# A change to a kernel

A Trainium2 kernel in raw Bass. Each change is traced through the code before it is run; then its result is given, and at the end why.

## The inputs

The reference program's inputs, by name, type and shape:

~~~text
x: float32 [4, 512, 512]
ctx_512: float32 [4, 512, 128]
L0_xattn_W0: float32 [8, 128, 64]
L0_xattn_a_self0: float32 [8, 64]
L0_xattn_a_neigh0: float32 [8, 64]
L0_xattn_b0: float32 [8, 64]
L0_xattn_W1: float32 [8, 512, 64]
L0_xattn_a_self1: float32 [8, 64]
L0_xattn_a_neigh1: float32 [8, 64]
L0_xattn_b1: float32 [8, 64]
L0_ffn_Wr: float32 [512, 1]
L0_ffn_br: float32 [1]
L0_ffn_W1: float32 [512, 2048]
L0_ffn_b1: float32 [2048]
L0_ffn_W2: float32 [2048, 512]
L0_ffn_b2: float32 [512]
L1_xattn_Wq: float32 [2048, 512]
L1_xattn_w_kc_q: float32 [16, 128, 384]
L1_xattn_w_kc_kv: float32 [16, 128, 128]
L1_xattn_W_qr: float32 [16, 384, 64]
L1_xattn_W_kr: float32 [16, 128, 64]
L1_xattn_Wo: float32 [512, 2048]
L1_ffn_SU_ug: float32 [512]
L1_ffn_SU_dp: float32 [2048]
L1_ffn_Wscale_ug: float32 [4096]
L1_ffn_Wscale_dp: float32 [512]
L1_ffn_W_up: float32 [2048, 512]
L1_ffn_W_gate: float32 [2048, 512]
L1_ffn_W_down: float32 [512, 2048]
~~~

## The kernel

This version passes the check below. Parts that the changes do not touch are left out, as marked.

~~~python
from contextlib import ExitStack
import concourse.bass as bass
from concourse import mybir
ALU = mybir.AluOpType
ACT = mybir.ActivationFunctionType
AX = mybir.AxisListType
F32 = mybir.dt.float32
P = 128
B, N, D = 4, 512, 512
NT = N // P
T = B * NT
KD = D // P
# ... lines 13 to 24 left out
def layernorm_stats(dve, act, x_res, stats, mean_var, std, rstd, sems):
    stats_done, var_done, std_done, rstd_done = sems
    def on_vector(before=lambda t: None):
        for t in range(T):
            before(t)
            dve.bn_stats(stats[:, t, :], x_res[:, t, :]).then_inc(stats_done, 1)
        dve.wait_ge(stats_done, T)
        for t in range(T):
            dve.bn_aggr(mean_var[:, t, :], stats[:, t, :]).then_inc(stats_done, 1)
        dve.wait_ge(stats_done, 2 * T)
        dve.tensor_scalar(std[:, :], mean_var[:, :, 1], LN_EPS, None, ALU.add).then_inc(var_done, 1)
        dve.wait_ge(std_done, 1)
        dve.reciprocal(rstd[:, :], std[:, :]).then_inc(rstd_done, 1)
        dve.wait_ge(rstd_done, 1)
    def on_scalar():
        act.wait_ge(var_done, 1)
        act.activation(std[:, :], std[:, :], ACT.Sqrt).then_inc(std_done, 1)
    return on_vector, on_scalar
def gat_step(nc, sem, d, x_res, ident, ident_ready, ffn_w1, ffn_loaded):
    with ExitStack() as ctx:
        sb = lambda name, shape: ctx.enter_context(nc.sbuf_tensor(name, shape, F32))
        ps = lambda name, shape: ctx.enter_context(nc.psum_tensor(name, shape, F32))
        mean_var = sb("g_mean_var", [P, T, 2])
        std, rstd = sb("g_std", [P, T]), sb("g_rstd", [P, T])
        weights = [sb("g_w0", [P, 1, GH * GO]), sb("g_w1", [P, KD, GH * GO])]
        vectors = [sb("g_v0", [P, 1, 2 * GH]), sb("g_v1", [P, KD, 2 * GH])]
        a_rows = sb("g_a_rows", [P, 4, GH * GO])
        bias = sb("g_bias", [P, 2, GH * GO])
        ctx_in = sb("g_ctx_in", [P, B, N])
        ctx_t = sb("g_ctx_t", [P, 2, N])
        hidden_t = sb("g_hidden_t", [P, 2, GP, N])
        head_out, low = sb("g_head_out", [P, 2, NT, P]), sb("g_low", [P, N])
        mask = sb("g_mask", [P, 2, NT, N])
        row_min, mask_max = sb("g_row_min", [P, NT]), sb("g_mask_max", [P, NT])
        feat = sb("g_feat", [P, 2, NT, GH * GO])
        self_neigh = sb("g_self_neigh", [P, 2, NT, 2 * GH])
        self_part = sb("g_self_part", [P, 2, NT, GH])
        neigh_row = sb("g_neigh_row", [P, 2, N])
        NA, NE = 4, 5
        base = sb("g_base", [P, NA, N])
        expo = sb("g_expo", [P, NE, N])
        neg_max, sums, rsums = sb("g_neg_max", [P, 8]), sb("g_sums", [P, 2, NT, 2]), sb("g_rsums", [P, NT, 2])
        NS = 4
        probs_t = sb("g_probs_t", [P, NS, NT, P])
        product = low
        stats = head_out[:, 0, 0, 0:T * 6].rearrange("p (t s) -> p t s", t=T)
        neigh_ps = [ps(f"g_neigh_ps{i}", [P, N]) for i in range(2)]
# ... lines 72 to 78 stand in the diff
        mask_step, parts_ready = sem("g_mask_step"), sem("g_parts_ready")
        neigh_filled, row_ready, base_ready = sem("g_neigh_filled"), sem("g_row_ready"), sem("g_base_ready")
        relu_ready, expo_ready, exp_done = sem("g_relu_ready"), sem("g_expo_ready"), sem("g_exp_done")
        rsum_ready = sem("g_rsum_ready")
        turned, turn_free = sem("g_turned"), sem("g_turn_free")
        attn_done, out_free = sem("g_attn_done"), sem("g_out_free")
        low_ready, low_exp, elu_ready = sem("g_low_ready"), sem("g_low_exp"), sem("g_elu_ready")
        x_added = sem("g_x_added")
        SEGMENTS = [(0, 0), (0, 1), (1, 0), (1, 1)]
        SEG = GH * NT
        TILES = len(SEGMENTS) * SEG
        HEADS, PAIRS = TILES // NT, TILES // (2 * NT)
        MASK_STEPS = 4 * NT + 1
        LAG = NT
        DIVIDE, LOW_EXP, ELU = 13, 14, 15
        def extras(i):
            segment, step = i // SEG, i % SEG
            found = []
            if step in (16, 24) and SEGMENTS[segment][0] == 0:
                found.append(("pair", segment, (step - 16) // 8))
            if step in (0, 8) and segment and SEGMENTS[segment - 1][0] == 0:
                found.append(("pair", segment - 1, 2 + step // 8))
            if segment + 1 < len(SEGMENTS):
                if step == 13:
                    found.append(("self", segment + 1, 0))
                if step in (15, 19, 23, 27):
                    found.append(("feature", segment + 1, (step - 15) // 4))
            return found
        order = [("self", 0, 0)] + [("feature", 0, t) for t in range(NT)]
        for i in range(TILES):
            order += [("tile", i // SEG, i % SEG)] + extras(i)
        USES = len(order)
        assert USES % 2 == 0
        def use_of(*use):
            return order.index(use)
        butterflies = DownButterflies(sem, d["down_t"], d["down_turned"], a_rows, sb)
        block = ctx.enter_context(nc.Block())
# ... lines 116 to 125 stand in the diff
            butterflies.load_and_store(sp)
        @block.gpsimd
        def _(pool):
            pool.sem_inc(base_ready, 8)
            with pool.Fori(0, B // 2) as p:
                for i in range(TILES):
                    head, (layer, graph) = i // NT, SEGMENTS[i // SEG]
                    pool.wait_ge(row_ready, p * HEADS + head + 1)
                    pool.wait_ge(expo_ready, p * TILES + i + 1)
                    pool.tensor_tensor(base[:, i % NA, :], mask[:, graph, i % NT, :], neigh_row[:, head % 2, :],
                                       ALU.add).then_inc(base_ready, 1)
                    if i % (2 * NT) == 2 * NT - 1:
                        step = i // (2 * NT)
                        butterflies.step(pool, 2 * p + step // butterflies.STEPS, step % butterflies.STEPS)
        @block.tensor
        def _(pe):
            pe.sem_inc(attn_done, NS)
            pe.wait_ge(ident_ready, 16)
            pe.wait_ge(vectors_ready, 2 + 2 * KD)
            with pe.Fori(0, B // 2) as p:
                def turn(u, pieces, source_ready):
                    pe.wait_ge(turn_free, p * USES + u + 1)
                    pe.wait_ge(*source_ready)
                    for c, piece in enumerate(pieces):
                        last = pe.transpose(turn_ps[u % 2][:, c * P:(c + 1) * P], piece, ident[:, :])
                    last.then_inc(turned, 1)
                def source(segment, c, t):
                    layer, graph = SEGMENTS[segment]
                    at = slice(t * P, (t + 1) * P)
                    return ctx_t[:, graph, at] if layer == 0 else hidden_t[:, graph, c, at]
# ... lines 156 to 225 left out
        def _(act):
            act.sem_inc(relu_ready, 8)
            for i, name in enumerate(("a_self0", "a_neigh0", "a_self1", "a_neigh1")):
                act.dma_start(a_rows[:, i, :], d[name].rearrange("h o -> (h o)").partition_broadcast(P)
                              ).then_inc(w_loaded, 16)
            act.dma_start(weights[0][:, 0, :], d["W0"]).then_inc(w_loaded, 16)
            act.dma_start(weights[1][:, :, :], d["W1"]).then_inc(w_loaded, 16)
            for i, name in enumerate(("b0", "b1")):
                act.dma_start(bias[:, i, :], d[name].rearrange("h o -> (h o)").partition_broadcast(P)
                              ).then_inc(w_loaded, 16)
            layernorm_stats(None, act, x_res, stats, mean_var, std, rstd, ln_sems)[1]()
            with act.Fori(0, B // 2) as p:
                def neighbour_row(head):
                    act.wait_ge(neigh_filled, p * HEADS + head + 1)
                    act.wait_ge(base_ready, p * TILES + NT * head + NT)
                    act.activation(neigh_row[:, head % 2, :], neigh_ps[head % 2][:, :], ACT.Copy, scale=SLOPE
                                   ).then_inc(row_ready, 1)
                neighbour_row(0)
                for i in range(TILES - SEG + LOW_EXP + 3 * 8 + 1):
                    if i < TILES:
                        segment, head, t = i // SEG, i // NT, i % NT
                        if i % SEG == 0:
                            act.wait_ge(parts_ready, p * len(SEGMENTS) + segment + 1)
                        act.wait_ge(expo_ready, p * TILES + i - 2 + 1 + NA)
                        act.activation(relu_ps[i % 2][:, :], neigh_ps[head % 2][:, :], ACT.Relu,
                                       bias=self_part[:, segment % 2, t, head % GH:head % GH + 1], scale=1.0 - SLOPE
                                       ).then_inc(relu_ready, 1)
                    if 1 <= i <= TILES:
                        n = i - 1
                        act.wait_ge(expo_ready, p * TILES + n + 1 + NA)
                        act.activation(expo[:, n % NE, :], expo[:, n % NE, :], ACT.Exp,
                                       bias=neg_max[:, n % 8:n % 8 + 1], scale=-1.0,
                                       accum_out=sums[:, n // 8 % 2, n % NT, n // NT % 2:n // NT % 2 + 1]
                                       ).then_inc(exp_done, 1)
                    if i % NT == 2 and i // NT + 1 < HEADS:
                        neighbour_row(i // NT + 1)
                    if i >= LOW_EXP and (i - LOW_EXP) % 8 == 0:
                        act.wait_ge(low_ready, p * PAIRS + (i - LOW_EXP) // 8 + 1)
                        act.activation(low[:, :], low[:, :], ACT.Exp).then_inc(low_exp, 1)
        @block.vector
        def _(dve):
            dve.sem_inc(expo_ready, NA)
# ... lines 268 to 274 stand in the diff
                    for side in range(2):
                        if n_products:
                            dve.wait_ge(vectors_ready, n_products)
                        dve.tensor_tensor(product[:, :], weights[layer][:, c, :], a_rows[:, 2 * layer + side, :],
                                          ALU.mult).then_inc(product_done, 1)
                        n_products += 1
                        dve.wait_ge(product_done, n_products)
                        dve.tensor_reduce(vectors[layer][:, c, side * GH:(side + 1) * GH],
# ... lines 283 to 289 stand in the diff
                    tile = lambda t: bass.ds(p * 2 * NT + graph * NT + t, 1)
                    own = mask[:, graph, :, :]
                    def normed(t):
                        dve.tensor_scalar(own[:, t, :], x_res[:, tile(t), :].rearrange("p a c -> p (a c)"),
                                          mean_var[:, tile(t), 0], rstd[:, tile(t)], ALU.subtract, ALU.mult
                                          ).then_inc(mask_step, 1)
                    def complement(t):
                        dve.wait_ge(mask_step, first + NT)
                        dve.tensor_scalar(own[:, t, :], own[:, t, :], -1.0, 1.0, ALU.mult, ALU.add
                                          ).then_inc(mask_step, 1)
                    def smallest(t):
                        dve.wait_ge(mask_step, first + 2 * NT)
                        dve.tensor_reduce(row_min[:, t:t + 1], own[:, t, :], AX.X, ALU.min).then_inc(mask_step, 1)
                    def scaled(t):
                        if t == 0:
                            dve.wait_ge(mask_step, first + 3 * NT)
                            dve.tensor_scalar(mask_max[:, :], row_min[:, :], MASK_VAL, None, ALU.mult
                                              ).then_inc(mask_step, 1)
                            dve.wait_ge(mask_step, first + 3 * NT + 1)
                        dve.tensor_scalar(own[:, t, :], own[:, t, :], MASK_VAL, mask_max[:, t:t + 1],
                                          ALU.mult, ALU.subtract).then_inc(mask_step, 1)
                    return [(step, t) for step in (normed, complement, smallest, scaled) for t in range(NT)]
                def self_copy(segment):
                    u = use_of("self", segment, 0)
                    dve.wait_ge(turned, p * USES + u + 1)
                    columns = turn_ps[u % 2][:, 0:NT * 2 * GH].rearrange("p (t h) -> p t h", t=NT)
                    dve.tensor_scalar(self_part[:, segment % 2, :, :], columns[:, :, 0:GH], 1.0 - SLOPE, None,
                                      ALU.mult).then_inc(parts_ready, 1)
                    dve.tensor_copy(self_neigh[:, segment % 2, :, :], columns).then_inc(turn_free, 1)
# ... lines 319 to 345 left out
                def elu(pair):
# ... lines 347 to 350 left out
                    if layer == 1:
                        q = pair % GP
                        x_part = x_res[:, bass.ds(p * 2 * NT + graph * NT, NT), q * P:(q + 1) * P]
# ... lines 354 to 356 left out
                dve.tensor_copy(ctx_t[:, :, :], ctx_in[:, bass.ds(2 * p, 2), :]).then_inc(ctx_ready, 1)
# ... lines 358 to 468 left out
def routed_ffn_step(nc, sem, d, x_res, ident, ffn_w1, ffn_loaded, down_mixed):
    with ExitStack() as ctx:
        sb = lambda name, shape: ctx.enter_context(nc.sbuf_tensor(name, shape, F32))
# ... lines 472 to 474 left out
        stats, mean_var = sb("r_stats", [P, T, 6]), sb("r_mean_var", [P, T, 2])
        std, rstd = sb("r_std", [P, T]), sb("r_rstd", [P, T])
        wr_row, b2_row = sb("r_wr_row", [P, D]), sb("r_b2_row", [P, D])
        br, b1 = sb("r_br", [P, 1]), sb("r_b1", [P, KH])
        before, not_before = sb("r_before", [P, NT, N]), sb("r_not_before", [P, NT, N])
# ... lines 480 to 488 left out
        expo, weight = sb("r_expo", [P, PT]), sb("r_weight", [P, T])
        total, rtotal = sb("r_total", [P, 2]), sb("r_rtotal", [P, 2])
        onehot, onehot_t = sb("r_onehot", [P, PT, P]), sb("r_onehot_t", [P, T, P])
# ... lines 492 to 501 left out
        ln_sems = [sem("r_stats_done"), sem("r_var_done"), sem("r_std_done"), sem("r_rstd_done")]
# ... lines 503 to 524 left out
        def _(pool):
            for pair in range(2):
                for i in range(PT):
                    pool.wait_ge(y_ready, pair * PT + i + 1)
                    tile = pair * PT + i
                    pool.tensor_tensor(x_res[:, tile, :], x_res[:, tile, :], y[:, i, :], ALU.add
# ... lines 531 to 534 left out
        def _(pe):
# ... lines 536 to 585 left out
            for tile in range(T):
# ... lines 587 to 592 left out
        def _(act):
            layernorm_stats(None, act, x_res, stats, mean_var, std, rstd, ln_sems)[1]()
# ... lines 595 to 610 left out
        def _(dve):
            layernorm_stats(dve, None, x_res, stats, mean_var, std, rstd, ln_sems)[0]()
            dve.wait_ge(loaded, 16 * LOADS)
            for pair in range(2):
# ... lines 615 to 617 left out
                for i in range(PT):
                    tile = pair * PT + i
                    dve.tensor_scalar(y[:, i, :], x_res[:, tile, :], mean_var[:, tile, 0:1], rstd[:, tile:tile + 1],
# ... lines 621 to 669 left out
                for g in range(2):
                    at = (2 * pair + g) * NT
                    w = dve.tensor_scalar(weight[:, at:at + NT], expo[:, g * NT:(g + 1) * NT], rtotal[:, g:g + 1],
                                          None, ALU.mult)
                w.then_inc(total_step, 1)
                dve.wait_ge(gathered, pair + 1)
                dve.tensor_copy(fx_t[:, :, pair * P:(pair + 1) * P],
                                fx_ps[:, :].rearrange("p (c r) -> p c r", c=KD)).then_inc(fx_copied, 1)
                for half in range(2):
                    dve.wait_ge(turned, 2 * pair + half + 1)
                    at = pair * PT + half * NT
                    dve.tensor_copy(onehot_t[:, at:at + NT, :], turn_ps[half][:, :].rearrange(
                        "p (t n) -> p t n", t=NT)).then_inc(turn_copied, 1)
            for r in range(2):
                dve.wait_ge(out_filled, r + 1)
                dve.tensor_tensor(picks_out[:, r, :], row_ps[r][:, :], b2_row[:, :], ALU.add).then_inc(out_ready, 1)
            dve.wait_ge(total_step, 8)
            dve.wait_ge(y_added, T)
            for tile in range(T):
                dve.wait_ge(scattered, tile + 1)
                dve.scalar_tensor_tensor(x_res[:, tile, :], turn_ps[tile % 2][:, :], weight[:, tile:tile + 1],
                                         x_res[:, tile, :], ALU.mult, ALU.add).then_inc(x_updated, 1)
def cross_attention_step(nc, sem, d, x_res, ident):
    with ExitStack() as outer:
        F32R = mybir.dt.float32r
        HIGH, LOW = 0, 1
        keep = lambda name, shape, dt=F32: outer.enter_context(nc.sbuf_tensor(name, shape, dt))
        XP = XH // 2
        q_w = keep("x_q_w", [P, KD, XH * XR])
# ... lines 699 to 704 stand in the diff
            KC = DCQ // P
            wq = sb("x_wq", [P, 2, XH, P])
# ... lines 707 to 717 stand in the diff
            o_high, o_low = sem("x_o_high_done"), sem("x_o_low_done")
            block = ctx.enter_context(nc.Block())
            AP_, QP, OP = 2, KD * 2, XH
            wo_v = d["wo"]
            LOADS = 7
            @block.sync
            def _(sp):
                sp.dma_start(kcq_t[:, :, :, :], d["kcq"]).then_inc(a_loaded, 16)
                sp.dma_start(wqr[:, :, :, :], d["wqr"]).then_inc(a_loaded, 16)
                def load_q(c):
                    sp.dma_start(wq[:, c % 2, :, :], d["wq"][:, :, c * P:(c + 1) * P]).then_inc(q_loaded[c % 2], 16)
                def load_o(n):
                    at = 4 * (n % 2)
                    sp.dma_start(wo_t[:, at:at + 4, :], wo_v[:, 4 * n:4 * n + 4, :]).then_inc(o_loaded[n % 2], 16)
                load_q(0)
                load_q(1)
                sp.wait_ge(filled, AP_)
                load_o(0)
                for c in range(2, KD):
                    sp.wait_ge(filled, AP_ + 2 * (c - 1))
                    load_q(c)
                load_o(1)
                for n in range(2, XH // 4):
                    sp.wait_ge(filled, AP_ + QP + 4 * (n - 1))
                    load_o(n)
            @block.gpsimd
            def _(pool):
                steps = 0
                def step(ins):
# ... lines 747 to 750 left out
                pool.wait_ge(ctx_loaded, 16 * LOADS)
# ... lines 752 to 756 left out
            def _(pe):
# ... lines 758 to 769 left out
                                             start=(c == 0), stop=(c == KC - 1))
                    last.then_inc(filled, 1)
                    use += 1
                pe.wait_ge(copied, AP_)
                for c in range(KD):
                    pe.wait_ge(q_loaded[c % 2], 16 * (c // 2 + 1))
                    for half in range(2):
                        out = begin()
                        for i in range(8):
                            h = half * 8 + i
                            last = pe.matmul(out[:, i * XR:(i + 1) * XR], wq[:, c % 2, h, :],
                                             latent[:, h, :], start=True, stop=True)
                        last.then_inc(filled, 1)
                        use += 1
                pe.wait_ge(ctx_loaded, 16 * LOADS)
                for h in range(XH):
                    out = begin()
                    pe.wait_ge(o_loaded[h // 4 % 2], 16 * (h // 8 + 1))
                    if h >= 4:
                        pe.wait_ge(o_low, h - 3)
                    pe.matmul(out[:, :], kckv[:, h, :], wo_t[:, h % 8, :], start=True, stop=True).then_inc(filled, 1)
                    use += 1
            @block.scalar
            def _(act):
                H = F_IN // 2
                ctx_t_v = d["ctx_t"].rearrange("b f n -> f b n")
                for dst, src in ((kv_t[:, :, :], ctx_t_v), (swapped_t[0:H, :, :], ctx_t_v[H:F_IN]),
                                 (swapped_t[H:F_IN, :, :], ctx_t_v[0:H]), (cos_t[:, :], d["cos_t"]),
                                 (sin_t[:, :], d["sin_t"]),
# ... lines 799 to 810 stand in the diff
                    dve.tensor_copy(latent[:, half * 8:(half + 1) * 8, :], mm_ps[use % 4][:, :].rearrange(
                        "p (h r) -> p h r", h=8)).then_inc(copied, 1)
                    use += 1
                for c in range(KD):
                    for half in range(2):
                        dve.wait_ge(filled, use + 1)
                        dve.tensor_copy(q_w[:, c, half * N:(half + 1) * N], mm_ps[use % 4][:, :]).then_inc(copied, 1)
                        use += 1
                for h in range(XH):
                    dve.wait_ge(o_high, h + 1)
                    dve.tensor_tensor(o_split[LOW][:, h, :], mm_ps[use % 4][:, :],
                                      o_split[HIGH][:, h, :].bitcast(F32), ALU.subtract).then_inc(o_low, 1)
                    use += 1
# ... lines 824 to 831 stand in the diff
            kv_now = sb("x_kv_now", [P, N])
            kv_split = [sb("x_kv_high", [P, NT, F_IN], F32R), sb("x_kv_low", [P, NT, F_IN], F32R)]
            kq_split = [sb("x_kq_high", [P, 2, 2, N], F32R), sb("x_kq_low", [P, 2, 2, N], F32R)]
            neg_max, sums, rsums = sb("x_neg_max", [P, 8]), sb("x_sums", [P, 8]), sb("x_rsums", [P, 8])
            probs_split = [sb("x_probs_high", [P, 2, NT, N], F32R), sb("x_probs_low", [P, 2, NT, N], F32R)]
            LS = 3
            latent_split = [sb("x_latent_high", [P, LS, N], F32R), sb("x_latent_low", [P, LS, N], F32R)]
            score_ps = [ps(f"x_score_ps{i}", [P, N]) for i in range(2)]
            turn_ps = [ps(f"x_turn_ps{i}", [P, N]) for i in range(2)]
# ... lines 841 to 847 stand in the diff
            kq_high = sem("x_kq_high")
            scored, max_ready, exp_done = sem("x_scored"), sem("x_max_ready"), sem("x_exp_done")
            rsum_ready, probs_ready = sem("x_rsum_ready"), sem("x_probs_ready")
            latent_filled, latent_high, latent_free = sem("x_latent_filled"), sem("x_latent_high"), sem("x_latent_free")
            out_filled, out_free = sem("x_out_filled"), sem("x_out_free")
            TILES = XH * NT
            PT = 2 * NT
            USES = NT + TILES
            KQ = 2 * XP
            OUTS = XP * NT
            LU = 1 + XH
            OUT_STEPS = (2, 3, 5, 6)
            LAG = 3
            STEPS = TILES + 2 * NT
            def output_at(i):
                pair, step = i // PT - 2, i % PT
                return (pair, OUT_STEPS.index(step)) if pair >= 0 and step in OUT_STEPS else None
            def keys_at(i):
                if i == 0:
                    return 1
                return (i // PT + 2) if i % PT == PT - 1 and i // PT + 2 < XP else None
            block = ctx.enter_context(nc.Block())
            @block.tensor
            def _(pe):
                def turn_y(b, t):
                    pe.wait_ge(turn_free, b * USES + t + 1)
                    pe.wait_ge(y_ready, b * NT + t + 1)
                    for c in range(KD):
                        last = pe.transpose(turn_ps[t % 2][:, c * P:(c + 1) * P], expo[:, t, c * P:(c + 1) * P],
# ... lines 877 to 895 left out
                def graph(b, final):
# ... lines 897 to 900 left out
                    for i in range(STEPS):
# ... lines 902 to 939 left out
                        if output_at(i):
                            output(b, *output_at(i))
# ... lines 942 to 962 left out
            def _(act):
# ... lines 964 to 967 left out
                def graph(b, final):
                    act.wait_ge(turned, b * USES + NT)
                    act.wait_ge(latent_filled, b * LU + 1 + 2)
                    act.activation(kv_split[HIGH][:, :, :], latent_ps[:, :].rearrange("p (k f) -> p k f", k=NT),
                                   ACT.Copy).then_inc(latent_high, 1)
                    for i in range(STEPS):
                        if i < TILES:
                            act.wait_ge(max_ready, b * TILES + i + 1)
                            act.activation(expo[:, i % NE, :], score_ps[i % 2][:, :], ACT.Exp,
                                           bias=neg_max[:, i % 8:i % 8 + 1], accum_out=sums[:, i % 8:i % 8 + 1]
                                           ).then_inc(exp_done, 1)
                        pair, step = i // PT + 1, i % PT
                        if pair < XP and step in (1, 5):
                            kq_highs(b * KQ + 2 * pair + (step == 5), pair % 2, int(step == 5))
                        n = i - LAG
                        if 0 <= n < TILES:
                            h, t = n // NT, n % NT
                            act.wait_ge(turned, b * USES + NT + n + 1)
                            if t == 0:
                                act.wait_ge(latent_filled, b * LU + h + 2)
                            act.activation(probs_split[HIGH][:, h % 2, :, t * P:(t + 1) * P],
                                           turn_ps[n % 2][:, :].rearrange("p (k n) -> p k n", k=NT), ACT.Copy
                                           ).then_inc(turn_high, 1)
                        if i >= 2 * NT and i % NT == 2:
                            h = i // NT - 2
                            act.wait_ge(out_filled, b * OUTS + (h - LS) // 2 * NT + NT + 2 * NT)
                            act.wait_ge(latent_filled, b * LU + 1 + h + 1 + 2)
                            act.activation(latent_split[HIGH][:, h % LS, :], latent_ps[:, :], ACT.Copy
                                           ).then_inc(latent_high, 1)
                    if not final:
# ... lines 998 to 1004 stand in the diff
                    graph(b, final=False)
                graph(B - 1, final=True)
            @block.vector
            def _(dve):
                def normed(b, t):
                    dve.tensor_scalar(expo[:, t, :], x_res[:, bass.ds(b * NT + t, 1), :].rearrange("p a c -> p (a c)"),
                                      mean_var[:, bass.ds(b * NT + t, 1), 0], rstd[:, bass.ds(b * NT + t, 1)],
                                      ALU.subtract, ALU.mult).then_inc(y_ready, 1)
                def y_copy(b, t):
                    dve.wait_ge(turned, b * USES + t + 1)
                    dve.tensor_copy(y_t[:, :, t * P:(t + 1) * P], turn_ps[t % 2][:, :].rearrange(
                        "p (c n) -> p c n", c=KD)).then_inc(turn_free, 1)
                def kv_copy(b):
                    dve.tensor_copy(kv_now[:, :], kv_t[:, bass.ds(b, 1), :].rearrange("p a n -> p (a n)")
                                    ).then_inc(kv_ready, 1)
                def kq_lows(count, parity, which):
                    dve.wait_ge(kq_high, count + 1)
                    dve.tensor_tensor(kq_split[LOW][:, parity, which, :], project_ps[which][:, :],
                                      kq_split[HIGH][:, parity, which, :].bitcast(F32), ALU.subtract
# ... lines 1024 to 1035 stand in the diff
                            dve.reciprocal(rsums[:, n % 8:n % 8 + 1], sums[:, n % 8:n % 8 + 1]).then_inc(rsum_ready, 1)
                            dve.wait_ge(rsum_ready, b * TILES + n + 1)
                            dve.tensor_scalar(expo[:, n % NE, :], expo[:, n % NE, :], rsums[:, n % 8:n % 8 + 1], None,
                                              ALU.mult).then_inc(probs_ready, 1)
                        if i >= 2 * NT and i % NT == 3:
                            h = i // NT - 2
                            dve.wait_ge(latent_high, b * LU + 1 + h + 1)
                            dve.tensor_tensor(latent_split[LOW][:, h % LS, :], latent_ps[:, :],
                                              latent_split[HIGH][:, h % LS, :].bitcast(F32), ALU.subtract
                                              ).then_inc(latent_free, 1)
                        if i == 1:
                            dve.wait_ge(latent_high, b * LU + 1)
                            dve.tensor_tensor(kv_split[LOW][:, :, :], latent_ps[:, :].rearrange(
                                "p (k f) -> p k f", k=NT), kv_split[HIGH][:, :, :].bitcast(F32), ALU.subtract
                                ).then_inc(latent_free, 1)
                        pair, step = i // PT + 1, i % PT
                        if pair < XP and step in (1, 5):
                            which = int(step == 5)
                            kq_lows(b * KQ + 2 * pair + which, pair % 2, which)
                        n = i - LAG - 1
                        if 0 <= n < TILES:
                            h, t = n // NT, n % NT
                            at = slice(t * P, (t + 1) * P)
                            dve.wait_ge(turn_high, b * TILES + n + 1)
                            dve.tensor_tensor(probs_split[LOW][:, h % 2, :, at],
                                              turn_ps[n % 2][:, :].rearrange("p (k n) -> p k n", k=NT),
                                              probs_split[HIGH][:, h % 2, :, at].bitcast(F32), ALU.subtract
                                              ).then_inc(turn_free, 1)
                        if not final and i == TILES - 1:
                            kv_copy(b + 1)
                        if not final and 0 <= i - TILES < NT:
                            t = i - TILES
                            dve.wait_ge(turned, b * USES + USES - NT + t + 1)
                            normed(b + 1, t)
                        if not final and 0 <= i - TILES - LAG - 1 < NT:
                            y_copy(b + 1, i - TILES - LAG - 1)
                    if not final:
                        for which in range(2):
                            kq_lows((b + 1) * KQ + which, 0, which)
                    for t in range(NT):
                        update(b, XP - 1, t)
                def update(b, pair, t):
                    dve.wait_ge(out_filled, b * OUTS + pair * NT + t + 1 + 2 * NT)
                    x_tile = x_res[:, bass.ds(b * NT + t, 1), :].rearrange("p a c -> p (a c)")
                    dve.tensor_tensor(x_tile, x_tile, out_ps[:, :], ALU.add).then_inc(out_free, 1)
                dve.sem_inc(turn_free, 2)
# ... lines 1082 to 1088 stand in the diff
                for t in range(NT):
                    y_copy(0, t)
                for which in range(2):
                    kq_lows(which, 0, which)
                with dve.Fori(0, B - 1) as b:
                    graph(b, final=False)
                graph(B - 1, final=True)
def gated_ffn_step(nc, sem, d, x_res, ident, out):
    F32R = mybir.dt.float32r
    with ExitStack() as ctx:
        sb = lambda name, shape, dt=F32: ctx.enter_context(nc.sbuf_tensor(name, shape, dt))
        ps = lambda name, shape: ctx.enter_context(nc.psum_tensor(name, shape, F32))
        stats, mean_var = sb("f_stats", [P, T, 6]), sb("f_mean_var", [P, T, 2])
        std, rstd = sb("f_std", [P, T]), sb("f_rstd", [P, T])
        hadamard, su_up = sb("f_hadamard", [P, P]), sb("f_su_up", [P, KD])
        scales = sb("f_scales", [P, 2, KF])
        scale_now = sb("f_scale_now", [P, 2, 2])
        y, y_t, half_t = sb("f_y", [P, NT, D]), sb("f_y_t", [P, KD, N]), sb("f_half_t", [P, KD, N])
        mixed = [sb("f_mixed_high", [P, B, KD, N], F32R), sb("f_mixed_low", [P, B, KD, N], F32R)]
        WCOLS = 2 * KD * P + D
        raw = sb("f_raw", [P, 2, WCOLS])
        split = [sb("f_w_high", [P, 2, WCOLS], F32R), sb("f_w_low", [P, 2, WCOLS], F32R)]
        silu, z = sb("f_silu", [P, 2, N]), sb("f_z", [P, 2, N])
        z_split = [sb("f_z_high", [P, 2, N], F32R), sb("f_z_low", [P, 2, N], F32R)]
        turn_ps = [ps(f"f_turn_ps{i}", [P, N]) for i in range(2)]
        gate_ps = [ps(f"f_gate_ps{i}", [P, N]) for i in range(2)]
        up_ps = [ps(f"f_up_ps{i}", [P, N]) for i in range(2)]
        down_ps = [ps(f"f_down_ps{i}", [P, N]) for i in range(2)]
        HIGH, LOW = 0, 1
# ... lines 1118 to 1121 left out
        ln_sems = [sem("f_stats_done"), sem("f_var_done"), sem("f_std_done"), sem("f_rstd_done")]
# ... lines 1123 to 1131 left out
        def _(sp):
# ... lines 1133 to 1150 left out
            for b in range(B):
                sp.wait_ge(down_free, ((KF - 1) * B + b + 1) * NT + 2)
                sp.dma_start(out_v[b], x_res[:, b * NT:(b + 1) * NT, :]).then_inc(stored, 16)
# ... lines 1154 to 1252 left out
        def _(act):
# ... lines 1254 to 1283 left out
            layernorm_stats(None, act, x_res, stats, mean_var, std, rstd, ln_sems)[1]()
# ... lines 1285 to 1306 left out
        def _(dve):
            dve.sem_inc(z_ready, 2)
            dve.sem_inc(down_free, 2)
            layernorm_stats(dve, None, x_res, stats, mean_var, std, rstd, ln_sems)[0]()
# ... lines 1311 to 1313 left out
            def normed(b):
                if b:
                    dve.wait_ge(turned, b * KD)
                for t in range(NT):
                    tile = b * NT + t
                    dve.tensor_scalar(y[:, t, :], x_res[:, tile, :], mean_var[:, tile, 0:1], rstd[:, tile:tile + 1],
# ... lines 1320 to 1347 left out
            def update(g, b):
                s = g * B + b
                for t in range(NT):
                    dve.wait_ge(down_filled, s * NT + t + 1 + 2 * NT)
                    dve.tensor_tensor(x_res[:, b * NT + t, :], x_res[:, b * NT + t, :], down_ps[t % 2][:, :],
                                      ALU.add).then_inc(down_free, 1)
# ... lines 1354 to 1358 left out
            for b in range(B):
# ... lines 1360 to 1366 left out
                if b:
                    update(0, b - 1)
            def chunk(g, i):
                hidden(g, i, 0)
                update(g - 1, B - 1)
                for b in range(1, B):
                    hidden(g, i, b)
                    update(g, b - 1)
# ... lines 1375 to 1378 left out
            update(KF - 1, B - 1)
def build(nc, a, out):
    with ExitStack() as ctx:
        sem = lambda name: ctx.enter_context(nc.semaphore(name))
        x_res = ctx.enter_context(nc.sbuf_tensor("x_res", [P, T, D], F32))
# ... lines 1384 to 1387 left out
        with ExitStack() as ffn:
# ... lines 1389 to 1394 left out
            gat_step(nc, sem, dict(x=a["x"], ctx_t=a["ctx_t"], W0=a["gat_w0"], W1=a["gat_w1"],
# ... lines 1396 to 1399 left out
                     x_res, ident, ident_ready, ffn_w1, ffn_loaded)
            routed_ffn_step(nc, sem, dict(Wr=a["L0_ffn_Wr"], br=a["L0_ffn_br"], b1=a["ffn_b1"], b2=a["L0_ffn_b2"],
# ... lines 1402 to 1404 left out
                            x_res, ident, ffn_w1, ffn_loaded, down_mixed)
        cross_attention_step(nc, sem, dict(wq=a["wq"], kcq=a["kcq"], wqr=a["wqr"],
                                           wo=a["wo"], kckv=a["kckv"], wkr=a["wkr"],
                                           ctx_t=a["ctx_t"],
                                           cos_t=a["cos_t"], sin_t=a["sin_t"]), x_res, ident)
        gated_ffn_step(nc, sem, dict(up_gate=a["up_gate"], down=down_mixed, hadamard=a["hadamard"],
                                     su_up=a["su_up"], up_scale=a["up_scale"], gate_scale=a["gate_scale"]),
                       x_res, ident, out)
def laid_out(i):
    import numpy as np
    def columns(v):
        return v.reshape(-1, P).T
# ... lines 1417 to 1424 left out
    return {**{n: i[n] for n in names}, "ctx_t": swap("ctx_512", 0, 2, 1),
# ... lines 1426 to 1435 left out
def constants():
    import numpy as np
    f32 = np.float32
    row, column = np.arange(N).reshape(NT, P).T[:, :, None], np.arange(N)[None, None, :]
# ... lines 1440 to 1450 left out
    return {"cos_t": np.ascontiguousarray(cos.T), "sin_t": np.ascontiguousarray(sin.T), "hadamard": hadamard,
            "ident": np.eye(P, dtype=f32), "ones": np.ones((P, P), f32), "slots": slots,
            "before": (column < row).astype(f32), "not_before": (column >= row).astype(f32)}
def kernel(**inputs):
# ... lines 1455 to 1459 left out
    arrays.update(constants())
# ... lines 1461 to 1465 left out
~~~

## The check

Each version is built for the chip and then run in the instruction-level simulator with its race detector on. The run must end, and the outputs must be finite and agree with the reference within bounds. A version can fail by a data race, a semaphore race, a deadlock, NaN or inf, wrong values, a read of memory that it has not written, or a refusal by the build. The simulator fills memory that was never written with NaN and refuses most reads of bytes that still belong to an earlier tile.

## Change 1, to the kernel above

~~~diff
--- before.py
+++ after.py
@@ -72,7 +72,7 @@
         relu_ps = [ps(f"g_relu_ps{i}", [P, N]) for i in range(2)]
         turn_ps = [ps(f"g_turn_ps{i}", [P, N]) for i in range(2)]
         out_ps = [ps(f"g_out_ps{i}", [P, N]) for i in range(2)]
-        x_loaded, w_loaded = sem("g_x_loaded"), sem("g_w_loaded")
+        x_loaded, w_loaded = [sem(f"g_x_loaded{b}") for b in range(B)], sem("g_w_loaded")
         ctx_loaded, ctx_ready = sem("g_ctx_loaded"), sem("g_ctx_ready")
         ln_sems = [sem("g_stats_done"), sem("g_var_done"), sem("g_std_done"), sem("g_rstd_done")]
         product_done, vectors_ready = sem("g_product_done"), sem("g_vectors_ready")
@@ -116,10 +116,12 @@
         @block.sync
         def _(sp):
             for b in range(B):
+                if b == 1:
+                    sp.wait_ge(w_loaded, 16 * 8)
                 sp.dma_start(x_res[:, b * NT:(b + 1) * NT, :],
-                             d["x"][b].rearrange("(t p) c -> p t c", p=P)).then_inc(x_loaded, 16)
-                sp.dma_start(ctx_in[:, b, :], d["ctx_t"][b]).then_inc(ctx_loaded, 16)
-            sp.wait_ge(w_loaded, 16 * 8)
+                             d["x"][b].rearrange("(t p) c -> p t c", p=P)).then_inc(x_loaded[b], 16)
+                if b == 0:
+                    sp.dma_start(ctx_in[:, :, :], d["ctx_t"].rearrange("b f n -> f b n")).then_inc(ctx_loaded, 16)
             sp.dma_start(ffn_w1[:, :, :], d["ffn_w1"]).then_inc(ffn_loaded, 16)
             sp.sem_inc(butterflies.stored, 16)
             sp.wait_ge(vectors_ready, 2 + 2 * KD)
@@ -268,7 +270,7 @@
             dve.sem_inc(turn_free, 2)
             dve.sem_inc(out_free, 2)
             dve.wait_ge(w_loaded, 16 * 8)
-            dve.wait_ge(ctx_loaded, 16 * B)
+            dve.wait_ge(ctx_loaded, 16)
             n_products = 0
             for layer in range(2):
                 for c in range([1, KD][layer]):
@@ -283,7 +285,7 @@
                                           product[:, :].rearrange("p (h o) -> p h o", h=GH), AX.X, ALU.add
                                           ).then_inc(vectors_ready, 1)
             layernorm_stats(dve, None, x_res, stats, mean_var, std, rstd, ln_sems)[0](
-                lambda t: dve.wait_ge(x_loaded, 16 * (t // NT + 1)) if t % NT == 0 else None)
+                lambda t: dve.wait_ge(x_loaded[t // NT], 16) if t % NT == 0 else None)
             with dve.Fori(0, B // 2) as p:
                 def mask_of(graph):
                     first = p * 2 * MASK_STEPS + graph * MASK_STEPS
@@ -699,6 +701,7 @@
         o_split = [keep("x_o_high", [P, XH, D], F32R), keep("x_o_low", [P, XH, D], F32R)]
         kr_w = keep("x_kr_w", [P, XH * XR])
         kv_t = keep("x_kv_t", [P, B, N])
+        mean_var, rstd = keep("x_mean_var", [P, T, 2]), keep("x_rstd", [P, T])
         with ExitStack() as ctx:
             sb = lambda name, shape: ctx.enter_context(nc.sbuf_tensor(name, shape, F32))
             ps = lambda name, shape: ctx.enter_context(nc.psum_tensor(name, shape, F32))
@@ -707,11 +710,13 @@
             kcq_t = sb("x_kcq_t", [P, KC, XH, P])
             wqr, latent = sb("x_wqr", [P, KC, XH, XR]), sb("x_latent", [P, XH, XR])
             kckv = sb("x_kckv", [P, XH, P])
+            stats, std = sb("x_stats", [P, T, 6]), sb("x_std", [P, T])
             wo_t = kcq_t[:, :, :, :].rearrange("p c h k -> p (c h k)")[:, 0:8 * D].rearrange("p (h o) -> p h o", h=8)
             swapped_t = sb("x_swapped_t", [P, B, N])
             cos_t, sin_t = sb("x_cos_t", [P, N]), sb("x_sin_t", [P, N])
             mm_ps = [ps(f"x_mm_ps{i}", [P, N]) for i in range(4)]
             ctx_loaded, rope_step = sem("x_ctx_loaded"), sem("x_rope_step")
+            ln_sems = [sem("x_stats_done"), sem("x_var_done"), sem("x_std_done"), sem("x_rstd_done")]
             a_loaded, q_loaded = sem("x_a_loaded"), [sem(f"x_q_loaded{i}") for i in range(2)]
             o_loaded = [sem(f"x_o_loaded{i}") for i in range(2)]
             filled, copied = sem("x_filled"), sem("x_copied")
@@ -799,12 +804,14 @@
                                  (kr_w[:, :].rearrange("p (h r) -> p h r", h=XH), d["wkr"]),
                                  (kckv[:, :, :], d["kckv"])):
                     act.dma_start(dst, src).then_inc(ctx_loaded, 16)
+                layernorm_stats(None, act, x_res, stats, mean_var, std, rstd, ln_sems)[1]()
                 for h in range(XH):
                     use = AP_ + QP + h
                     act.wait_ge(filled, use + 1)
                     act.activation(o_split[HIGH][:, h, :], mm_ps[use % 4][:, :], ACT.Copy).then_inc(o_high, 1)
             @block.vector
             def _(dve):
+                layernorm_stats(dve, None, x_res, stats, mean_var, std, rstd, ln_sems)[0]()
                 use = 0
                 for half in range(AP_):
                     dve.wait_ge(filled, use + 1)
@@ -824,8 +831,6 @@
         with ExitStack() as ctx:
             sb = lambda name, shape, dt=F32: ctx.enter_context(nc.sbuf_tensor(name, shape, dt))
             ps = lambda name, shape: ctx.enter_context(nc.psum_tensor(name, shape, F32))
-            stats, mean_var = sb("x_stats", [P, T, 6]), sb("x_mean_var", [P, T, 2])
-            std, rstd = sb("x_std", [P, T]), sb("x_rstd", [P, T])
             NE = 4
             expo = sb("x_expo", [P, NE, N])
             y_t = sb("x_y_t", [P, KD, N])
@@ -841,7 +846,6 @@
             latent_ps, out_ps = ps("x_latent_ps", [P, N]), ps("x_out_ps", [P, D])
             project_ps = [ps(f"x_project_ps{i}", [P, N]) for i in range(2)]
             PRODUCTS = ((HIGH, LOW), (LOW, HIGH), (HIGH, HIGH))
-            ln_sems = [sem("x_stats_done"), sem("x_var_done"), sem("x_std_done"), sem("x_rstd_done")]
             y_ready, kv_ready = sem("x_y_ready"), sem("x_kv_ready")
             turned, turn_high, turn_free = sem("x_turned"), sem("x_turn_high"), sem("x_turn_free")
             projected, project_free = sem("x_projected"), sem("x_project_free")
@@ -998,7 +1002,6 @@
                         for which in range(2):
                             kq_highs((b + 1) * KQ + which, 0, which)
                 act.sem_inc(exp_done, 2)
-                layernorm_stats(None, act, x_res, stats, mean_var, std, rstd, ln_sems)[1]()
                 for which in range(2):
                     kq_highs(which, 0, which)
                 with act.Fori(0, B - 1) as b:
@@ -1024,12 +1027,12 @@
                                       ).then_inc(project_free, 1)
                 def graph(b, final):
                     for i in range(STEPS):
+                        if i and output_at(i - 1):
+                            update(b, *output_at(i - 1))
                         if i < TILES:
                             dve.wait_ge(scored, b * TILES + i + 1)
                             dve.tensor_reduce(neg_max[:, i % 8:i % 8 + 1], score_ps[i % 2][:, :], AX.X, ALU.max,
                                               negate=True).then_inc(max_ready, 1)
-                        if i and output_at(i - 1):
-                            update(b, *output_at(i - 1))
                         if 1 <= i <= TILES:
                             n = i - 1
                             dve.wait_ge(exp_done, b * TILES + n + 1 + 2)
@@ -1082,7 +1085,6 @@
                 dve.sem_inc(project_free, 2)
                 dve.sem_inc(latent_free, 1)
                 dve.sem_inc(out_free, 1)
-                layernorm_stats(dve, None, x_res, stats, mean_var, std, rstd, ln_sems)[0]()
                 kv_copy(0)
                 for t in range(NT):
                     normed(0, t)
~~~

### Trace

**Step 1. Hunks in order.**
- H1: `x_loaded` becomes four semaphores, one per graph `b`.
- H2: on SP, `wait_ge(w_loaded, 128)` moves ahead of the `b == 1` load. The x loads use `x_loaded[b]`. One DMA fills all of `ctx_in` [P, 4, 512] for 16.
- H3: DVE waits `ctx_loaded` for 16 instead of 64.
- H4: DVE waits `x_loaded[t // NT]` for 16.
- H5: `mean_var` and `rstd` of cross attention go to the outer `keep` scope.
- - H6: `stats`, `std` and `ln_sems` go to the first inner scope.
- - H7: both halves of `layernorm_stats` run in the first block.
- - H8, H9: the old allocations and semaphores leave the second scope.
- H11, H13: the old calls leave the second block.
- - H11: `update` moves ahead of the `scored` wait and the max reduce in DVE `graph`.

**Step 2. GAT x loads.** Can a wait pass before its data? `x_loaded[b]` gets exactly one DMA, so 16 is its full count, and the Trainium skill's DMA page says only the full 16 means that all data landed. DVE waits at t = 0, 4, 8, 12 for b = 0, 1, 2, 3, and `bn_stats` of t = 5 reads tile 5, inside b = 1. That is tighter than the shared counter was.

**Step 3. SP wait.** Can `w_loaded` fail to reach 128? ACT issues four row loads, W0, W1 and two biases: 8 DMAs, 128. Before them stands only `act.sem_inc(relu_ready, 8)`, so none of these loads depends on SP. SP goes x[0], ctx, wait 128, x[1], x[2], x[3], ffn_w1. DVE needs w_loaded and ctx first, then x[0], and nothing SP waits on before x[3] comes from DVE. No cycle. `ffn_w1` still follows the wait.

**Step 4. Context DMA.** Shapes: `ctx_t` is laid out [B, 128, 512], and "b f n -> f b n" gives [128, 4, 512], equal to `ctx_in`. The same rearrangement already fills `kv_t` [P, B, N]. The SBUF side steps partitions only in dim 0, and the last dim is contiguous. There is one increment of 16 and one wait of 16. The later `tensor_copy` of `ctx_in[:, bass.ds(2 * p, 2), :]` is on DVE behind that wait. Any other user of `x_loaded` or `ctx_loaded` in the omitted GAT lines cannot be seen.

**Step 5. Names and lifetime in cross attention.** `mean_var` and `rstd` are written in block one and read by `normed` in block two. They live in `outer`, so neither inner scope can reuse their bytes. `stats` and `std` are used only by `layernorm_stats`, wholly inside block one. Writers: `bn_stats` fills all 16 rows of `stats`, `bn_aggr` all 16 pairs, `reciprocal` all 16 columns of `rstd`. Nothing is read before it is written.

**Step 6. Is x_res final when block one starts?** The last writer is the routed step's `scalar_tensor_tensor` into `x_res[:, tile, :]`, in an earlier block on DVE. The new reader is `bn_stats`, first on DVE in the next block. What orders them is the boundary between steps. The gated step shows the same use: cross attention ends in `update(b, XP - 1, t)`, whose last `out_free` is awaited by nothing printed, and `f_stats` is read immediately after the boundary. The boundary therefore has to order completed writes, or that version would race. The Pool add to `x_res` is covered by `dve.wait_ge(y_added, T)` as well. Nothing printed in block one writes `x_res`.

**Step 7. Deadlock in block one?** DVE: 16 `bn_stats`, wait 16, 16 `bn_aggr`, wait 32, add, then `std_done` 1. ACT: its DMA issues carry no printed wait, then it waits `var_done` 1, runs Sqrt, increments `std_done`. ACT's next work is `filled` for use = AP_ + QP + h. PE fills `mm_ps` and waits on `copied`, which DVE supplies after the statistics. The statistics need only ACT, and ACT is not yet waiting on PE. There is no cycle. The SP waits on `filled` are merely delayed.

**Step 8. Semaphores and space.** `ln_sems` are used once, ending at 32, 1, 1, 1. They stay held in `build`'s scope, just as `filled` and `copied`, which also end nonzero, already do. The four `ln_sems` are only moved, and GAT has three more semaphores. First-scope growth is 128 + 64 + 384 + 64 = 640 bytes per partition. The total cannot be formed, since DCQ is unseen. The second scope shrinks by 448 bytes.

**Step 9. What block two lost.** On DVE the removed waits were `stats_done`, `std_done` and `rstd_done`; on ACT, `var_done`. After removal DVE does `kv_copy(0)`, which reads `kv_t` finished in block one, and `normed(0, t)`, which reads block-one results. ACT goes to `kq_highs`, whose body is omitted. Its DVE partner waits on `kq_high`. The removed waits guarded only the statistics.

**Step 10. Moved update, order of data.** At DVE step i, `update` waits `out_filled` for PE's output of step i-1. Outputs fall at steps 2, 3, 5, 6 of a group, updates at 3, 4, 6, 7. First trip: pair 0, t = 0 is output at i = 18 and updated at i = 19. Last: pair 7 exceeds the loop's steps (STEPS = 72, groups up to 8 give pair 6), so pair 7 uses the trailing calls, unchanged. Did `scored` protect `x_tile` or `out_ps`? The `out_filled` wait protects `out_ps`, and successive updates remain in DVE order. The PE-side `out_free` wait is in omitted lines. With one `out_ps` bank and `out_free` seeded at 1, output k needs update k-1 complete, so `out_filled` k also covers the earlier x update.

**Step 11. Moved update, deadlock?** The only new edge is output(i-1) before reduce(i), hence before exp(i) and the rest of ACT step i. Does PE output(i-1) need any of these? The latents of pair p are heads 2p and 2p+1. ACT takes head 2p+1's high part at 4(2p+3)+2 = 8p+14 and DVE its low at 8p+15; the first output is at 8p+18. The previous output's update is at DVE step i-1 or earlier.
Turn slots: with a PE lag of 3, tile i-4 at PE step i-1 needs `turn_free` of i-6, given at DVE step i-2.
Score slots: even if PE scores tile i+1 at step i-1, it needs exp(i-1), whose max is from DVE step i-1.
ACT latent wait: at ACT step 8p+22 (h = 2p+3) it needs pair p's fourth output at PE step 8p+22. That output needs the update at DVE step 8p+22, which now stands before reduce(8p+22) and so cannot wait on it. This even shortens the chain.
`kq_highs` runs at residues 1 and 5, but new edges exist only at 3, 4, 6, 7. The exact PE order in lines 902 to 939 is unseen.

**Step 12. Counts.** `max_ready`, `out_free` and `out_filled` totals are unchanged, as are `neg_max` slots i % 8. The reduce still waits `scored` i+1.

**Step 13. Weighing.** No printed line gives a fault. The riskiest new access is `bn_stats` reading `x_res` straight after the routed step. It is closed by the block boundary on which `f_stats` also depends. Next is the moved `update`, closed by the out_filled count and the 8p+15 against 8p+18 distance. The forecast is that the version would pass.

Verdict before the run: it passes the check (chance of passing: 89 in 100).

### Result

The version passed the check.

## Why change 1 passed

A near version failed with a semaphore race:

~~~text
SemaphoreRace: DVE (I-4329) waits for semaphore $102 g_x_loaded >= 32, which can be met by SP (I-71) (incremented it to 32) and also by SP (I-73) (incremented it to 64): on hardware the wait may pass after either.
~~~

From that version to this one:

~~~diff
--- before.py
+++ after.py
@@ -73,5 +73,5 @@
         turn_ps = [ps(f"g_turn_ps{i}", [P, N]) for i in range(2)]
         out_ps = [ps(f"g_out_ps{i}", [P, N]) for i in range(2)]
-        x_loaded, w_loaded = sem("g_x_loaded"), sem("g_w_loaded")
+        x_loaded, w_loaded = [sem(f"g_x_loaded{b}") for b in range(B)], sem("g_w_loaded")
         ctx_loaded, ctx_ready = sem("g_ctx_loaded"), sem("g_ctx_ready")
         ln_sems = [sem("g_stats_done"), sem("g_var_done"), sem("g_std_done"), sem("g_rstd_done")]
@@ -120,5 +120,5 @@
                     sp.wait_ge(w_loaded, 16 * 8)
                 sp.dma_start(x_res[:, b * NT:(b + 1) * NT, :],
-                             d["x"][b].rearrange("(t p) c -> p t c", p=P)).then_inc(x_loaded, 16)
+                             d["x"][b].rearrange("(t p) c -> p t c", p=P)).then_inc(x_loaded[b], 16)
                 if b == 0:
                     sp.dma_start(ctx_in[:, :, :], d["ctx_t"].rearrange("b f n -> f b n")).then_inc(ctx_loaded, 16)
@@ -286,5 +286,5 @@
                                           ).then_inc(vectors_ready, 1)
             layernorm_stats(dve, None, x_res, stats, mean_var, std, rstd, ln_sems)[0](
-                lambda t: dve.wait_ge(x_loaded, 16 * (t // NT + 1)) if t % NT == 0 else None)
+                lambda t: dve.wait_ge(x_loaded[t // NT], 16) if t % NT == 0 else None)
             with dve.Fori(0, B // 2) as p:
                 def mask_of(graph):
~~~

The easiest place to break is the `x_res` load. SP issues the loads for b = 1, 2 and 3 with no wait between them, each adding 16. The near version counted all four on one `x_loaded`, and DVE waited for `16 * (t // NT + 1)`. Its run stopped at `g_x_loaded >= 32`, which SP (I-71) or SP (I-73) can meet.

The message shows the rule: an increment that a wait did not count, but that could supply its count, must be ordered after that wait or after the increments that the wait counted. The Trainium skill's DMA page gives the chip reason: a DMA's engines finish independently, so two DMAs in flight on one semaphore can fill each other's count. Here `then_inc(x_loaded[b], 16)` gives each semaphore one DMA, and `dve.wait_ge(x_loaded[t // NT], 16)` needs all of it. `ctx_loaded` likewise has one DMA and a wait for 16.

The earlier kernel also used the shared counter and passed. There DVE first waited `ctx_loaded` for `16 * B` = 64, and the last context load was issued after every x load. Issue order alone does not order a later DMA's write after an earlier DMA's write, so what kept that version free of the race is not settled by the printed code. In this version the single context load follows only x[0].

The trace in hindsight. The forecast was right, and step 2 decided it: one DMA per semaphore, full count 16.

Step 1 is false in "H11, H13": the diff prints twelve hunks, so there is no thirteenth, and the old calls leave the second block in H10 and H12. Step 6 is false in "`f_stats` is read immediately after the boundary": `bn_stats` writes `f_stats` there and reads `x_res`. Step 13 repeats the slip with "on which `f_stats` also depends"; the dependent read is of `x_res`.

Steps 10 and 11 rested on left-out PE lines, and step 11's turn slots on an assumed "PE lag of 3". Steps 4 and 9 left omitted users and `kq_highs` open. Step 8 left the space total open. The result settles these for the build and the simulator; no chip run is shown.

To carry over. When loads are regrouped or a wait on another load semaphore is lowered, check each wait on a shared DMA counter for a later DMA in flight that could supply its count and is ordered neither after the wait nor after the increments that the wait counted; one semaphore per load with a wait for its full 16 closes it.
